# A change to a kernel

A Trainium2 kernel in raw Bass for eight cores. Each change is traced through the code before it is run; then its result is given, and at the end why.

## The kernel

This version passes the check below. Parts that the changes do not touch are left out, as marked.

~~~python
from contextlib import ExitStack
import numpy as np
import concourse.bass as bass
from concourse import mybir
F32 = mybir.dt.float32
ALU = mybir.AluOpType
ACT = mybir.ActivationFunctionType
AX = mybir.AxisListType
P = 128
CORES = 8
IMAGES = 16
IMG = IMAGES // CORES
TOK = 36
T = IMG * TOK
D = 256
C = D // P
HEADS = 16
HD = D // HEADS
PATCH = 768
# ... lines 20 to 26 stand in the diff
MOE = SHARED + ROUTED
EXPERTS, TOP2 = 4, 2
# ... lines 29 to 34 left out
STACKS = [3, 3, 3, 3, 2, 2]
STACK = max(STACKS)
# ... lines 37 to 48 stand in the diff
    at, out = 0, {}
    for name, n in names:
# ... lines 51 to 57 stand in the diff
    for name, n in ROWS.items():
        out[name] = slice(at, at + n)
# ... lines 60 to 74 left out
    last = f"e{EXPERTS - 1}_qkv"
# ... lines 76 to 80 left out
HALF = HEADS // 2
FIRST = P // 2
REST = T - FIRST
QUERIES = HALF + 1
SUMMED = 5
GROUP = 4
SPAN = 5
HALVES = 2
MIX_COLUMNS = 2 * HALVES * 2 * IMG * SPAN + HALVES * IMG * 2 * TOK
assert REST * HEADS == P
K_IDENT = 0
K_BLOCK = K_IDENT + P
# ... lines 93 to 98 left out
K_SHAPE = K_GROUP + GROUP
# ... lines 100 to 113 left out
def mix_places():
    first = np.zeros((P, 2, HALVES, IMG, 2, SPAN), np.float32)
# ... lines 116 to 119 left out
    rest = np.zeros((P, HALVES, IMG, 2 * TOK), np.float32)
# ... lines 121 to 124 left out
def build_tower(nc, patches, weights, biases, rows, residuals, router, gate, be2, constants, out):
    bcol, nbias = bias_columns()
    rowat, nrows = row_places()
    source, place, weight_columns, held = weight_pieces()
    with ExitStack() as ctx:
        def sb(name, shape):
            return ctx.enter_context(nc.sbuf_tensor(name, shape, F32))
        def sem(name):
            return ctx.enter_context(nc.semaphore(name))
        a_bank = [ctx.enter_context(nc.psum_tensor(f"a_bank{i}", [P, BANK], F32)) for i in range(3)]
        s_bank = ctx.enter_context(nc.psum_tensor("s_bank", [P, 2, BANK], F32))
        a_bank += [s_bank[:, 0], s_bank[:, 1]]
        f_bank = [ctx.enter_context(nc.psum_tensor(f"f_bank{i}", [P, BANK], F32)) for i in range(3)]
        w = sb("w", [P, held])
        kc = sb("kc", [P, K_SHAPE])
        bias = sb("bias", [P, nbias])
        row = sb("row", [P, nrows])
        first_row = sb("first_row", [P, P])
# ... lines 143 to 155 left out
        xt = sb("xt", [P, C, T])
        ut = sb("ut", [T, FF])
        hid = sb("hid", [P, FB, T])
        qk = sb("qk", [T, 2 * D])
        den = sb("den", [PADDED, HEADS])
        scratch = sb("scratch", [P, HEADS ** 3])
        taken = [0]
        def part(partitions, *shape):
# ... lines 164 to 169 left out
        xp = part(P, KP, T)
        qk_e = part(T, 2 * D)
        qk_pos = part(T, 2 * D)
# ... lines 173 to 180 stand in the diff
        top = sb("top", [T, 8])
        lim = sb("lim", [T, 1])
        taken[0] = 0
        heads_prod = part(P, QUERIES, HEADS, HD)
        q_sb = part(P, HALF, HD)
        q_rest = part(P, HD)
        hs = part(P, QUERIES, HEADS)
        hlim = part(P, QUERIES)
        heads_o = part(P, QUERIES, HD)
# ... lines 190 to 195 stand in the diff
        xt3 = part(P, C * IMG, STACK, TOK)
        kx = part(P, C, HB, T)
        v_stack = part(STACK * TOK, IMG, D)
# ... lines 199 to 214 left out
        res_rows = late_part(5, EXPERTS, D)
        out_b, gain1, bias1, bias2, gain2 = (res_rows[:, i] for i in range(5))
# ... lines 217 to 225 left out
        mx = sb("mx", [PADDED, HEADS])
        on = sb("on", [PADDED, D])
        ot = sb("ot", [P, C, T])
# ... lines 229 to 247 stand in the diff
        vx_ready, q_t_full, q_t_ready = sem("vx_ready"), sem("q_t_full"), sem("q_t_ready")
# ... lines 249 to 256 stand in the diff
        rest_ready, heads_full, heads_in, heads_exp, heads_out = (
# ... lines 258 to 260 left out
        attn_taken, residual_dma, bias1_ready, x1_gained = (
            sem(n) for n in ("attn_taken", "residual_dma", "bias1_ready", "x1_gained"))
# ... lines 263 to 280 left out
        def weight(name, k, n, cols):
            at = place[name].start + k * n
            return w[:, at + cols.start:at + cols.stop]
        def bc(name, c):
            at = bcol[name][0] + c
            return bias[:, at:at + 1]
        def ident(r, n):
            return kc[r.start:r.stop, K_IDENT + r.start:K_IDENT + r.start + n]
        def qk_banks(e):
            return (f_bank[1], f_bank[0], f_bank[2]) if e == 1 else (a_bank[0], a_bank[1], a_bank[3])
        def up_banks(e):
# ... lines 292 to 297 stand in the diff
        class Tally:
            def __init__(self, eng):
                self.eng, self.n = eng, {}
            def more(self, s, by=1):
                self.n[s.name] = self.n.get(s.name, 0) + by
                self.eng.wait_ge(s, self.n[s.name])
# ... lines 304 to 306 left out
        on_pe, not_on_pe = slice(0, SUMMED), slice(SUMMED, QUERIES)
# ... lines 308 to 310 left out
        def _(sp):
            def load(name):
                sp.dma_start(w[:, place[name]], weights[:, source[name]]).then_inc(w_dma[name], 16)
# ... lines 314 to 331 stand in the diff
                for i in range(IMG):
                    for s in range(STACK):
                        sp.dma_start(v_copies[TOK * s:TOK * (s + 1), i], v_tok[toks_of[i]]).then_inc(ev_dma, 16)
            sp.wait_ge(acc_ready, EXPERTS)
            sp.dma_start(out, acc[:]).then_inc(out_dma, 16)
            sp.wait_ge(out_dma, 16)
        @block.gpsimd
        def _(pool):
# ... lines 340 to 344 left out
            nc.gpsimd.memset(row[:], 0.0).then_inc(row_zero, 1)
            nc.gpsimd.memset(first_row[:], 0.0).then_inc(first_row_zero, 1)
            pool.wait_ge(first_row_zero, 1)
            nc.gpsimd.memset(first_row[0:1], 1.0).then_inc(first_row_set, 1)
            nc.gpsimd.memset(minus_half[:], -0.5).then_inc(half_set, 1)
# ... lines 350 to 356 stand in the diff
                                          .to_broadcast([T, HC])).then_inc(ones_set, 1)
# ... lines 358 to 361 left out
            cube = [P, HALF - SUMMED, HEADS, HD]
            pool.wait_ge(q_copied, 1)
            pool.wait_ge(first_copied, 1)
            nc.gpsimd.tensor_tensor(heads_prod[:, on_pool], q_sb[:, on_pool].unsqueeze(2).to_broadcast(cube),
                                    k_sb.unsqueeze(1).to_broadcast(cube), ALU.mult).then_inc(pool_products, 1)
            pool.wait_ge(first_copied, 2)
# ... lines 368 to 380 stand in the diff
                nc.gpsimd.tensor_tensor(x1_b, z[:], gain1[:, e], ALU.mult).then_inc(x1_gained, 1)
                pool.wait_ge(x1_gained, e + 1)
                pool.wait_ge(bias1_ready, 1)
                nc.gpsimd.tensor_tensor(x1_b, x1_b, bias1[:, e], ALU.add).then_inc(x1_b_ready, 1)
# ... lines 385 to 391 left out
        def _(pe):
            t = Tally(pe)
            def wait_weight(name):
                pe.wait_ge(w_dma[name], 16)
            def project(o, lhs, name, n, cols, kn=C, start=True, stop=True):
                for k in range(kn):
                    last = nc.tensor.matmul(o, lhs[:, k], weight(name, k, n, cols),
                                            start=start and k == 0, stop=stop and k == kn - 1)
                return last
            def transpose_tokens(o, src, n=C):
                for c in range(n):
                    last = nc.tensor.transpose(o[:, T * c:T * (c + 1)], src[:, P * c:P * (c + 1)], ident(tokens, T))
                return last
            def stay_warm(o, wait):
                for _ in range(WARM[wait]):
                    nc.tensor.matmul(o[:, 0:P], zeros[:], zeros[:], start=True, stop=True)
            def add_bias(o, name, cols=slice(None)):
                return nc.tensor.matmul(o, first_row[:, 0:o.shape[0]], row[:, rowat[name]][:, cols], start=True, stop=False)
# ... lines 410 to 412 left out
            def norm_transposed():
                for c in range(C):
                    t.more([norm_ready, norm_ready_act][c])
                    nc.tensor.transpose([a_bank[1], a_bank[3]][c][:, 0:T], z[:, P * c:P * (c + 1)], ident(tokens, T)
# ... lines 417 to 436 stand in the diff
                last = nc.tensor.matmul(total, xt[:, k], weight("tok_w2", k, D, slice(0, D)), start=False, stop=k == C - 1)
            last.then_inc(sum_full, 1)
            qkv_bank = [a_bank[0][0:T, 0:D], f_bank[1][0:T, 0:D], f_bank[2][0:T, 0:D]]
# ... lines 440 to 445 stand in the diff
            for j, full in ((1, qk_full), (2, v_full), (0, qk_full)):
                project(qkv_bank[j], xt, "l0_qkv", 3 * D, slice(D * j, D * (j + 1)), start=False).then_inc(full, 1)
            pe.wait_ge(residual_ready, 1)
# ... lines 449 to 452 left out
            pe.wait_ge(ones_set, IMG * C)
# ... lines 454 to 460 stand in the diff
            for c in range(C):
                pe.wait_ge(kv_ready, c + 1)
                for i in range(IMG):
                    n = [ROW, TOK][i]
# ... lines 465 to 471 stand in the diff
                                           ident(slice(0, PADDED), PADDED))
            last.then_inc(y_t_full, 1)
# ... lines 474 to 510 stand in the diff
            t.more(norm_t_ready, C)
            pe.wait_ge(gates_dma, 16 * 3)
# ... lines 513 to 546 stand in the diff
                add_bias(q_first[r], "l1_qkv_b", f)
            add_bias(k_first, "l1_qkv_b", slice(D, 2 * D))
            add_bias(v_first, "l1_qkv_b", slice(2 * D, 3 * D))
# ... lines 550 to 557 stand in the diff
            project(k_first, x_first, "l1_qkv", 3 * D, slice(D, 2 * D), start=False).then_inc(heads_full, 1)
# ... lines 559 to 564 stand in the diff
                    nc.tensor.matmul(q_rest_bank[r], x_rest[:, k, r], weight("l1_qkv", k, 3 * D, f),
                                     start=False, stop=k == C - 1)
            project(k_rest, x_rest, "l1_qkv", 3 * D, slice(D, 2 * D), start=False).then_inc(heads_full, 1)
            project(v_first, x_first, "l1_qkv", 3 * D, slice(2 * D, 3 * D), start=False).then_inc(heads_full, 1)
            stay_warm(a_bank[3], "scores")
# ... lines 570 to 576 stand in the diff
            sum_products(score_sums)
            pe.wait_ge(rest_step, 1)
            add_bias(v_rest, "l1_qkv_b", slice(2 * D, 3 * D))
            project(v_rest, x_rest, "l1_qkv", 3 * D, slice(2 * D, 3 * D), start=False).then_inc(heads_full, 1)
            pe.wait_ge(residual_ready, 4)
# ... lines 582 to 585 left out
            pe.wait_ge(dve_products, 2)
# ... lines 587 to 593 left out
            def mix(n):
                first = TOK * n // (2 * GROUP)
# ... lines 596 to 633 left out
            def transpose_qk(e):
                pe.wait_ge(eqk_copied, e + 1)
                _, q_t, k_t = qk_banks(e)
                transpose_tokens(k_t, qk[:, D:]).then_inc(eqk_t_full, 1)
                transpose_tokens(q_t, qk).then_inc(eqk_t_full, 1)
            def scores(e):
# ... lines 640 to 680 left out
            def project_out(e):
# ... lines 682 to 685 left out
                for k in range(C):
                    pe.wait_ge(o_t_ready, C * e + k + 1)
                    product = nc.tensor.matmul(o, ot[:, k], weight(f"e{e}_out", k, D, slice(0, D)),
# ... lines 689 to 693 left out
            def up(e, b, first=0, stop=C):
# ... lines 695 to 697 left out
                for k in range(first, stop):
                    pe.wait_ge(x1_ready, C * e + k + 1)
                    product = nc.tensor.matmul(up_banks(e)[0][b][0:T, :], x1[:, k],
# ... lines 701 to 707 left out
            def down(e, first, stop):
                wait_weight(f"e{e}_down")
                o, last = f_bank[1][0:T, 0:D], e == EXPERTS - 1
                for k in range(first, stop):
                    pe.wait_ge([relu_dve, relu_act][k // (FB // 2)], FB // 2 * e + k % (FB // 2) + 1)
                    product = nc.tensor.matmul(o, hid[:, k], weight(f"e{e}_down", k, D, slice(0, D)),
# ... lines 714 to 769 left out
            for e in range(EXPERTS):
# ... lines 771 to 786 left out
                else:
# ... lines 788 to 794 left out
                    down(e, 1, FB)
        @block.scalar
# ... lines 797 to 806 stand in the diff
                return o[:, T * c:T * (c + 1)]
            def scale_chunk():
                t.more(norm_centred)
                act_e.wait_ge(rstd_ready, rstd_of_norm[t.n[norm_centred.name] - 1])
                a.activation(z[:, P:], centred[:, P:], ACT.Identity, scale=rstd[:, 0:1]).then_inc(norm_ready_act, 1)
            def norm_taken(g=None, b=None):
# ... lines 813 to 817 left out
                else:
# ... lines 819 to 827 stand in the diff
                f, bank = slice(D * j, D * (j + 1)), [a_bank[0], f_bank[1]][j][0:T, 0:D]
                act_e.wait_ge(qk_full, n + 1)
                a.activation(qk_e[:, f], bank, ACT.Exp).then_inc(elu_exp, 1)
                a.activation(qk_pos[:, f], bank, ACT.Relu).then_inc(elu_exp, 1)
            act_e.wait_ge(q_t_full, 1)
            a.activation(xt[:].rearrange("p c t -> p (c t)"), a_bank[1][:, 0:C * T], ACT.Copy).then_inc(q_t_ready, 1)
            act_e.wait_ge(y_t_full, 1)
            y_t = a_bank[1][:, 0:C * PADDED].rearrange("p (c r) -> p c r", c=C)
            for i in range(IMG):
# ... lines 837 to 864 stand in the diff
                t.more(norm_t_full)
# ... lines 866 to 872 left out
            act_e.wait_ge(heads_full, 1)
            a.activation(k_sb.rearrange("p a d -> p (a d)"), f_bank[1][:, 0:D], ACT.Copy).then_inc(first_copied, 1)
            act_e.wait_ge(heads_full, 4)
            a.activation(v_sb, f_bank[2][:, 0:D].rearrange("p (a d) -> p d a", d=HD), ACT.Copy).then_inc(first_copied, 1)
# ... lines 877 to 900 left out
            def outputs_t(e):
                act_e.wait_ge(o_t_full, e + 1)
                for c in range(C):
                    o_t = a_bank[3][:, PADDED * c:PADDED * c + ROW * IMG].rearrange("p (i r) -> p i r", r=ROW)[:, :, 0:TOK]
                    a.activation(ot[:, c].rearrange("p (i t) -> p i t", t=TOK), o_t, ACT.Identity,
                                 bias=bc(f"e{e}_bv", c)).then_inc(o_t_ready, 1)
            def affine1(e):
                act_e.wait_ge(z1_t_full, e + 1)
                for c in range(C):
                    a.activation(x1[:, c], features(f_bank[2], c), ACT.Identity, scale=bc(f"e{e}_g1", c),
                                 bias=bc(f"e{e}_be1", c)).then_inc(x1_ready, 1)
# ... lines 912 to 969 left out
        def _(dve):
# ... lines 971 to 973 left out
            def step(ins):
                done[0] += 1
                ins.then_inc(dve_step, 1)
                dve.wait_ge(dve_step, done[0])
            def variance(src, n=0):
                step(v.bn_stats(stats[:], src))
                step(v.bn_aggr(mv[:, n], stats[:]))
                v.tensor_scalar(var_eps[:, n:n + 1], mv[:, n, 1:2], LN_EPS, None, ALU.add).then_inc(var_ready, 1)
# ... lines 982 to 984 left out
            def norm(src):
                v.tensor_scalar(centred[:], src, mv[:, 0, 0:1], None, ALU.subtract).then_inc(norm_centred, 1)
                t.more(norm_centred)
                t.more(rstd_ready)
                v.tensor_scalar(z[:, 0:P], centred[:, 0:P], rstd[:, 0:1], None, ALU.mult).then_inc(norm_ready, 1)
            def norm_taken(g=None, b=None):
# ... lines 991 to 994 left out
                else:
                    v.tensor_copy(xt[:, 1], a_bank[3][:, 0:T]).then_inc(norm_t_ready, 1)
            def select(values, least, first, count, ne, work):
# ... lines 998 to 1003 left out
                step(v.scalar_tensor_tensor(nth, nth, float(count), equal, ALU.is_le, ALU.mult))
                step(v.tensor_tensor(above, above, nth, ALU.add))
# ... lines 1006 to 1013 stand in the diff
            v.tensor_scalar(var_eps[:, 0:1], mv[:, 0, 1:2], 1 + LN_EPS, LN_EPS ** 2, ALU.mult, ALU.add
                            ).then_inc(var_ready, 1)
            v.tensor_scalar(var_eps[:, 1:2], mv[:, 0, 1:2], LN_EPS, None, ALU.add).then_inc(var_ready, 1)
            norm(total)
            v.tensor_copy(h[:], total)
            dve.wait_ge(bias_dma, 16)
            norm_taken("g1", "be1")
            t.more(rstd_ready)
            v.tensor_scalar(xa[:], total, mv[:, 0, 0:1], rstd[:, 1:2], ALU.subtract, ALU.mult).then_inc(residual_ready, 1)
            def elu(j, n):
# ... lines 1024 to 1029 stand in the diff
                v.tensor_scalar(vx[:, :, i, 0:P], f_bank[2][0:T, 0:D].rearrange("p (c f) -> p c f", f=P),
                                kc[tokens, K_IMAGE + i:K_IMAGE + i + 1], None, ALU.mult).then_inc(vx_ready, 1)
# ... lines 1032 to 1053 left out
            v.tensor_copy(h[:], total).then_inc(residual_ready, 1)
            norm_taken()
            dve.wait_ge(router_full, 1)
            v.tensor_reduce(lim[:], a_bank[3][0:T, 0:ROUTED], AX.X, ALU.max, negate=True).then_inc(router_in, 1)
            dve.wait_ge(router_exp, 1)
            step(v.tensor_reduce(lim[:], probs[:], AX.X, ALU.add))
            step(v.reciprocal(lim[:], lim[:]))
            step(v.tensor_scalar(probs[:], probs[:], lim[:, 0:1], None, ALU.mult))
# ... lines 1062 to 1078 stand in the diff
            v.tensor_copy(x_rest[:, 1].rearrange("p (a t) -> p a t", a=HEADS),
                          a_bank[3][:, FIRST:T].unsqueeze(1).to_broadcast([P, HEADS, REST])).then_inc(rest_ready, 1)
            def heads_of(o):
                return o.rearrange("p (a d) -> p a d", d=HD)
# ... lines 1083 to 1086 left out
                                ).then_inc(heads_in, 1)
            def masked(own, values):
# ... lines 1089 to 1101 stand in the diff
                            kc[:, K_ROLE:K_GROUP].unsqueeze(2).to_broadcast(quarter), ALU.mult).then_inc(rest_step, 1)
            dve.wait_ge(rest_step, 1)
# ... lines 1104 to 1113 left out
            dve.wait_ge(heads_full, 5)
            v.tensor_tensor(heads_prod[:, HALF], hs[:, HALF].unsqueeze(1).to_broadcast(square),
# ... lines 1116 to 1125 stand in the diff
            v.tensor_tensor(share, hlim[:, 0:HALF].unsqueeze(2).to_broadcast([P, HALF, GROUP]),
                            group.unsqueeze(1).to_broadcast([P, HALF, GROUP]), ALU.mult)
            step(v.tensor_reduce(heads_o[:, HALF], heads_prod[:, HALF], AX.X, ALU.add))
            v.scalar_tensor_tensor(omask_rest, heads_o[:, HALF].unsqueeze(1).to_broadcast([P, GROUP, HD]), hlim[:, HALF:],
                                   group.unsqueeze(2).to_broadcast([P, GROUP, HD]), ALU.mult, ALU.mult).then_inc(rest_out, 1)
# ... lines 1131 to 1263 left out
def kernel(**inputs):
# ... lines 1265 to 1267 left out
    patches = a["x"].reshape(CORES, IMG, 3, 6, 16, 6, 16).transpose(0, 2, 4, 6, 1, 3, 5).reshape(CORES, KP, P, T)
    patches = patches.transpose(0, 2, 1, 3)
# ... lines 1270 to 1275 left out
    for g, (e, n) in enumerate(UP_GROUPS):
        w[f"moe_up{g}"] = ups[e:e + n].reshape(n * P, D).T
        w[f"moe_down{g}"] = downs[e:e + n].transpose(0, 2, 1).reshape(n * P, D)
    w["l1_qkv"] = np.concatenate([a[f"L1_attn_W{n}"].T for n in "qkv"], axis=1)
# ... lines 1280 to 1286 stand in the diff
        iw, ib = f["in_proj_w"].T, f["in_proj_b"]
# ... lines 1288 to 1291 left out
                    f"e{e}_b1": f["lin1_b"], f"e{e}_g1": f["ln1_w"], f"e{e}_be1": f["ln1_b"]}
# ... lines 1293 to 1299 stand in the diff
        "weights": np.concatenate([chunks(w[n]) for n in source], axis=1),
        "biases": np.concatenate([vectors[n].reshape(k, P).T for n, (_, k) in bcol.items()], axis=1),
# ... lines 1302 to 1317 left out
~~~

## The check

Each version is built for the chip and then run in the instruction-level simulator with its race detector on. The run must end, and the outputs must be finite and agree with the reference within bounds. A version can fail by a data race, a semaphore race, a deadlock, NaN or inf, wrong values, a read of memory that it has not written, or a refusal by the build. The simulator fills memory that was never written with NaN and refuses most reads of bytes that still belong to an earlier tile.

## Change 1, to the kernel above

~~~diff
--- before.py
+++ after.py
@@ -20,7 +20,7 @@
 KP = PATCH // P
 FF = 1024
 FB = FF // P
-W1_PARTS = 3
+W1_PARTS = 2
 KW = KP // W1_PARTS
 BANK = 512
 SHARED, ROUTED, TOPK = 2, 16, 4
@@ -37,12 +37,12 @@
 STACK_AT = [sum(STACKS[:g]) for g in range(len(STACKS))]
 PER_BANK = BANK // P
 UP_GROUPS = [(e, min(PER_BANK, MOE - e)) for e in range(0, MOE, PER_BANK)]
-WARM = {"load": 4, "norm0": 1, "norm1": 4, "norm2": 6, "scores": 1, "heads": 5, "rest": 1, "back": 2,
+WARM = {"load": 7, "half": 2, "norm0": 1, "y": 4, "norm1": 8, "norm2": 6, "scores": 1, "heads": 5, "rest": 1, "back": 2,
         "norm4": 8}
 def softmax_order():
     return [c * HC + b * HB + s for b in range(2) for c in range(C) for s in range(HB)]
 def bias_columns():
-    names = [("tok_b1", C), ("g1", C), ("be1", C), ("g2", C), ("be2", C)]
+    names = [("tok_b1", C), ("g1", C), ("be1", C), ("g2", C), ("be2", C), ("l0_b1", FB)]
     for e in range(EXPERTS):
         names += [(f"e{e}_bq", C), (f"e{e}_bk", C), (f"e{e}_bv", C), (f"e{e}_b1", FB),
                   (f"e{e}_g1", C), (f"e{e}_be1", C)]
@@ -51,7 +51,7 @@
         out[name] = (at, n)
         at += n
     return out, at
-ROWS = {"tok_b2": D, "l0_qkv_b": 3 * D, "l0_out_b": D, "l0_b1": FF, "l0_b2": D, "l1_qkv_b": 3 * D, "l1_out_b": D,
+ROWS = {"tok_b2": D, "l0_qkv_b": 3 * D, "l0_out_b": D, "l0_b2": D, "l1_qkv_b": 3 * D, "l1_out_b": D,
         "gate_b": EXPERTS}
 def row_places():
     at, out = 0, {}
@@ -173,8 +173,7 @@
         vx = part(T, C, IMG, P + HC)
         kv = part(P, C, IMG, P + HC)
         y = part(PADDED, D)
-        act = scratch[0:T, 0:MOE * P].rearrange("p (e f) -> p e f", f=P)
-        act_t = scratch[:, MOE * P:MOE * (P + T)].rearrange("p (e t) -> p e t", t=T)
+        act_t = scratch[:, 0:MOE * T].rearrange("p (e t) -> p e t", t=T)
         probs = sb("probs", [T, ROUTED])
         gates = sb("gates", [T, ROUTED])
         pick = sb("pick", [T, 4, ROUTED])
@@ -190,6 +189,7 @@
         omask = part(P, HALF, GROUP, HD)
         omask_rest = part(P, GROUP, HD)
         share = part(P, HALF, GROUP)
+        pe_prod = heads_prod[:, 0:SUMMED].rearrange("p a b d -> p (a b d)").rearrange("p (s a b) -> p s a b", a=SUMMED, b=HEADS)
         x_first = part(P, C, P)
         x_rest = part(P, C, P)
         taken[0] = 0
@@ -229,19 +229,18 @@
         x1 = sb("x1", [P, C, T])
         acc = sb("acc", [T, D])
         w_dma = {name: sem(f"{name}_dma") for name in source}
-        patch_dma = [sem(f"patch_dma{k}") for k in range(W1_PARTS)]
-        ident_dma, bias_dma, row_dma, gates_dma = (
-            sem(n) for n in ("ident_dma", "bias_dma", "row_dma", "gates_dma"))
+        patch_dma, ident_dma, shape_dma, bias_dma, row_dma, gates_dma = (
+            sem(n) for n in ("patch_dma", "ident_dma", "shape_dma", "bias_dma", "row_dma", "gates_dma"))
         zeros_set, row_zero = sem("zeros_set"), sem("row_zero")
         first_row_zero, first_row_set = sem("first_row_zero"), sem("first_row_set")
         norm_centred, norm_ready, norm_ready_act = sem("norm_centred"), sem("norm_ready"), sem("norm_ready_act")
         norm_t_full, norm_t_ready = sem("norm_t_full"), sem("norm_t_ready")
         sum_full = sem("sum_full")
-        up_full, up_copied, up_t_full, hid_ready = sem("up_full"), sem("up_copied"), sem("up_t_full"), sem("hid_ready")
+        up_full, hid_ready = sem("up_full"), sem("hid_ready")
         var_ready, rstd_ready = sem("var_ready"), sem("rstd_ready")
         residual_ready = sem("residual_ready")
         half_set, dve_step = sem("half_set"), sem("dve_step")
-        tok_full, tok_copied, tok_t_full, tok_ready = (sem(n) for n in ("tok_full", "tok_copied", "tok_t_full", "tok_ready"))
+        tok_full, tok_ready = sem("tok_full"), sem("tok_ready")
         ones_set = sem("ones_set")
         qk_full, v_full = sem("qk_full"), sem("v_full")
         elu_exp, elu_ready = sem("elu_exp"), sem("elu_ready")
@@ -249,8 +248,8 @@
         kv_full, kv_ready, y_full, y_ready = sem("kv_full"), sem("kv_ready"), sem("y_full"), sem("y_ready")
         y_t_full, y_t_ready = sem("y_t_full"), sem("y_t_ready")
         router_full, router_in, router_exp = sem("router_full"), sem("router_in"), sem("router_exp")
-        moe_up_full, moe_gelu, moe_gated = sem("moe_up_full"), sem("moe_gelu"), sem("moe_gated")
-        moe_t_full, moe_t_ready = sem("moe_t_full"), sem("moe_t_ready")
+        moe_up_full, moe_gelu = sem("moe_up_full"), sem("moe_gelu")
+        shared_full, routed_full, routed_summed = sem("shared_full"), sem("routed_full"), sem("routed_summed")
         rest_step = sem("rest_step")
         rest_out, dve_products, pe_sums = sem("rest_out"), sem("dve_products"), sem("pe_sums")
         q_copied, first_copied, pool_products = sem("q_copied"), sem("first_copied"), sem("pool_products")
@@ -292,6 +291,11 @@
             if e + 1 < EXPERTS:
                 return f_bank[0:2], (f_bank[2], f_bank[0])
             return (a_bank[0], a_bank[2]), (f_bank[2], a_bank[1])
+        ffn_bank = [f_bank[1], a_bank[0], f_bank[2], f_bank[0]]
+        def routed_place(r):
+            if r < ROUTED - 2:
+                return [a_bank[0], a_bank[4], a_bank[1], a_bank[3]][r // 2 % 4][0:T, D * (r % 2):D * (r % 2 + 1)]
+            return [a_bank[3], f_bank[0]][r - (ROUTED - 2)][0:T, 0:D]
         rows_of = [slice(ROW * i, ROW * i + TOK) for i in range(IMG)]
         toks_of = [slice(TOK * i, TOK * (i + 1)) for i in range(IMG)]
         tokens = slice(0, T)
@@ -314,18 +318,18 @@
             names = iter(source)
             for k in range(W1_PARTS):
                 load(next(names))
-            sp.dma_start(kc[:], constants).then_inc(ident_dma, 16)
-            load(next(names))
-            sp.dma_start(bias[:], biases).then_inc(bias_dma, 16)
+            sp.dma_start(kc[:, K_IDENT:K_BLOCK], constants[:, K_IDENT:K_BLOCK]).then_inc(ident_dma, 16)
+            for _ in range(2):
+                load(next(names))
+            sp.dma_start(kc[:, K_BLOCK:], constants[:, K_BLOCK:]).then_inc(shape_dma, 16)
             for dst, src in ((rt, router), (gt, gate), (be2_rows, be2)):
                 sp.dma_start(dst[:], src).then_inc(gates_dma, 16)
             for name in names:
                 if name == f"e{EXPERTS - 1}_qkv":
-                    sp.wait_ge(sum_full, 3)
+                    sp.wait_ge(sum_full, 4)
+                    sp.dma_start(res_rows.rearrange("p a b c -> p (a b c)"),
+                                 residuals.rearrange("a b c -> (a b c)").partition_broadcast(T)).then_inc(residual_dma, 16)
                 load(name)
-            sp.wait_ge(sum_full, 4)
-            sp.dma_start(res_rows.rearrange("p a b c -> p (a b c)"),
-                         residuals.rearrange("a b c -> (a b c)").partition_broadcast(T)).then_inc(residual_dma, 16)
             for e in range(1, EXPERTS):
                 sp.wait_ge(ev_copied, e)
                 sp.wait_ge(ev_ready, e)
@@ -350,7 +354,7 @@
             pool.wait_ge(half_set, 1)
             for pad in (qt, on):
                 nc.gpsimd.memset(pad[:], 0.0).then_inc(pads_zero, 1)
-            pool.wait_ge(ident_dma, 16)
+            pool.wait_ge(shape_dma, 16)
             for i in range(IMG):
                 for c in range(C):
                     nc.gpsimd.tensor_copy(vx[:, c, i, P:], kc[tokens, K_IMAGE + i:K_IMAGE + i + 1]
@@ -368,13 +372,13 @@
             pool.wait_ge(heads_exp, 1)
             nc.gpsimd.tensor_tensor(heads_prod[:, on_pool], hs[:, on_pool].unsqueeze(2).to_broadcast(cube),
                                     v_sb.unsqueeze(1).to_broadcast(cube), ALU.mult).then_inc(pool_products, 1)
+            pool.wait_ge(residual_dma, 16)
+            nc.gpsimd.tensor_tensor(bias1, bias1, bias2, ALU.add).then_inc(bias1_ready, 1)
             root()
-            pool.wait_ge(residual_dma, 16)
             pool.wait_ge(norm_ready, 5)
             pool.wait_ge(norm_ready_act, 5)
             for e in range(EXPERTS):
                 nc.gpsimd.tensor_tensor(x_ob[:, e], z[:], out_b[:, e], ALU.add).then_inc(x_ob_ready, 1)
-            nc.gpsimd.tensor_tensor(bias1, bias1, bias2, ALU.add).then_inc(bias1_ready, 1)
             root()
             for e in range(EXPERTS):
                 pool.wait_ge(z1_ready, e + 1)
@@ -417,20 +421,22 @@
                                         ).then_inc(norm_t_full, 1)
             total = a_bank[2][0:T, 0:D]
             pe.wait_ge(zeros_set, 1)
-            stay_warm(a_bank[1], "load")
-            for k in range(KP):
-                if k % KW == 0:
-                    pe.wait_ge(patch_dma[k // KW], 16)
-                    wait_weight(f"tok_w1{k // KW}")
-                last = nc.tensor.matmul(a_bank[0][0:T, 0:D], xp[:, k], w[:, D * k:D * (k + 1)],
-                                        start=k == 0, stop=k == KP - 1)
-            last.then_inc(tok_full, 1)
+            stay_warm(f_bank[0], "load")
+            tok_bank = [a_bank[1], a_bank[0]]
+            pe.wait_ge(patch_dma, 16)
+            for part in range(W1_PARTS):
+                wait_weight(f"tok_w1{part}")
+                for c in range(C):
+                    for k in range(KW * part, KW * (part + 1)):
+                        last = nc.tensor.matmul(tok_bank[c][:, 0:T], w[:, D * k + P * c:D * k + P * (c + 1)], xp[:, k],
+                                                start=k == 0, stop=k == KP - 1)
+                    if part == W1_PARTS - 1:
+                        last.then_inc(tok_full, 1)
+                if part < W1_PARTS - 1:
+                    stay_warm(f_bank[0], "half")
             pe.wait_ge(row_dma, 16)
             pe.wait_ge(first_row_set, 1)
             add_bias(total, "tok_b2")
-            pe.wait_ge(ident_dma, 16)
-            pe.wait_ge(tok_copied, 1)
-            transpose_tokens(a_bank[1], z).then_inc(tok_t_full, 1)
             wait_weight("tok_w2")
             for k in range(C):
                 pe.wait_ge(tok_ready, k + 1)
@@ -440,6 +446,7 @@
             for j in range(3):
                 add_bias(qkv_bank[j], "l0_qkv_b", slice(D * j, D * (j + 1)))
             stay_warm(f_bank[0], "norm0")
+            pe.wait_ge(ident_dma, 16)
             norm_transposed()
             wait_weight("l0_qkv")
             t.more(norm_t_ready, C)
@@ -454,7 +461,6 @@
             for c in range(C):
                 nc.tensor.matmul(s_bank[:, c, 0:IMG * (P + HC)], qk[:, D + P * c:D + P * (c + 1)],
                                  vx[:, c].rearrange("p i f -> p (i f)"), start=True, stop=True).then_inc(kv_full, 1)
-            up_bank = [f_bank[1], a_bank[0]]
             pe.wait_ge(elu_ready, 2)
             transpose_tokens(a_bank[1], qk).then_inc(q_t_full, 1)
             pe.wait_ge(q_t_ready, 1)
@@ -465,7 +471,7 @@
                     last = nc.tensor.matmul(f_bank[0][ROW * i:ROW * i + n, (P + HC) * c:(P + HC) * (c + 1)],
                                             xt[:, c, TOK * i:TOK * i + n], kv[:, c, i], start=True, stop=True)
             last.then_inc(y_full, 1)
-            add_bias(up_bank[0][0:T, :], "l0_b1", slice(0, BANK))
+            stay_warm(f_bank[1], "y")
             pe.wait_ge(y_ready, 1)
             for c in range(C):
                 last = nc.tensor.transpose(a_bank[1][:, PADDED * c:PADDED * (c + 1)], y[:, P * c:P * (c + 1)],
@@ -474,37 +480,34 @@
             wait_weight("l0_out")
             pe.wait_ge(y_t_ready, IMG)
             project(total, xt, "l0_out", D, slice(0, D), start=False).then_inc(sum_full, 1)
-            add_bias(up_bank[1][0:T, :], "l0_b1", slice(BANK, FF))
             stay_warm(f_bank[2], "norm1")
             norm_transposed()
             pe.wait_ge(residual_ready, 2)
             add_bias(total, "l0_b2")
             wait_weight("l0_up")
             t.more(norm_t_ready, C)
-            def ffn_up(b, k):
-                last = nc.tensor.matmul(up_bank[b][0:T, :], xt[:, k], weight("l0_up", k, FF, slice(BANK * b, BANK * (b + 1))),
-                                        start=False, stop=k == C - 1)
-                if k == C - 1:
-                    last.then_inc(up_full, 1)
-            def ffn_transpose(b):
-                pe.wait_ge(up_copied, b + 1)
-                transpose_tokens([f_bank[2], f_bank[0]][b], ut[:, BANK * b:], FB // 2).then_inc(up_t_full, 1)
-            def ffn_down(first, stop):
-                for k in range(first, stop):
-                    pe.wait_ge(hid_ready, k // (FB // 2) + 1)
-                    last = nc.tensor.matmul(total, hid[:, k], weight("l0_down", k, D, slice(0, D)),
-                                            start=False, stop=k == FB - 1)
-                return last
-            for k in range(C):
-                ffn_up(0, k)
-            ffn_up(1, 0)
-            ffn_transpose(0)
-            ffn_up(1, 1)
+            def ffn_up(j):
+                if j >= len(ffn_bank):
+                    pe.wait_ge(hid_ready, j - len(ffn_bank) + 1)
+                for k in range(C):
+                    last = nc.tensor.matmul(ffn_bank[j % len(ffn_bank)][:, 0:T],
+                                            weight("l0_up", k, FF, slice(P * j, P * (j + 1))), xt[:, k],
+                                            start=k == 0, stop=k == C - 1)
+                last.then_inc(up_full, 1)
+            def ffn_down(j):
+                pe.wait_ge(hid_ready, j + 1)
+                return nc.tensor.matmul(total, hid[:, j], weight("l0_down", j, D, slice(0, D)),
+                                        start=False, stop=j == FB - 1)
+            lead = 3
+            for j in range(lead):
+                ffn_up(j)
             add_residual(total, h[:])
             wait_weight("l0_down")
-            ffn_down(0, 2)
-            ffn_transpose(1)
-            ffn_down(2, FB).then_inc(sum_full, 1)
+            for j in range(FB):
+                if j + lead < FB:
+                    ffn_up(j + lead)
+                last = ffn_down(j)
+            last.then_inc(sum_full, 1)
             stay_warm(f_bank[0], "norm2")
             norm_transposed()
             add_residual(total, h[:], start=True)
@@ -513,34 +516,46 @@
             for k in range(C):
                 last = nc.tensor.matmul(a_bank[3][0:T, 0:ROUTED], xt[:, k], rt[:, k], start=k == 0, stop=k == C - 1)
             last.then_inc(router_full, 1)
-            moe_bank = [f_bank[0], f_bank[1], f_bank[2], a_bank[4], a_bank[0]]
-            for g, (_, n) in enumerate(UP_GROUPS):
+            def moe_up(e):
+                g, j = divmod(e, PER_BANK)
+                _, n = UP_GROUPS[g]
                 wait_weight(f"moe_up{g}")
-                project(moe_bank[g][0:T, 0:n * P], xt, f"moe_up{g}", n * P, slice(0, n * P)).then_inc(moe_up_full, 1)
-            moe_t_bank = [a_bank[1], a_bank[3], f_bank[0], f_bank[1], f_bank[2]]
-            def moe_transposed(g):
-                e0, n = UP_GROUPS[g]
-                pe.wait_ge(moe_gated, g + 1)
-                for j in range(n):
-                    last = nc.tensor.transpose(moe_t_bank[g][:, T * j:T * (j + 1)], act[:, e0 + j], ident(tokens, T))
-                last.then_inc(moe_t_full, 1)
-            def moe_down(g):
-                e0, n = UP_GROUPS[g]
+                if e % 2 == 0 and e >= 6:
+                    pe.wait_ge(moe_gelu, e // 2 - 2)
+                for k in range(C):
+                    last = nc.tensor.matmul(f_bank[e // 2 % 3][:, T * (e % 2):T * (e % 2 + 1)],
+                                            weight(f"moe_up{g}", k, n * P, slice(P * j, P * (j + 1))), xt[:, k],
+                                            start=k == 0, stop=k == C - 1)
+                if e % 2:
+                    last.then_inc(moe_up_full, 1)
+            def moe_down(e):
+                g, j = divmod(e, PER_BANK)
+                r = e - SHARED
                 wait_weight(f"moe_down{g}")
-                pe.wait_ge(moe_t_ready, g + 1)
-                for j in range(n):
-                    last = nc.tensor.matmul(total, act_t[:, e0 + j], weight(f"moe_down{g}", j, D, slice(0, D)),
-                                            start=False, stop=e0 + j == MOE - 1)
-                return last
-            for g in range(3):
-                moe_transposed(g)
-            for g in range(len(UP_GROUPS)):
-                if g + 3 < len(UP_GROUPS):
-                    last = moe_down(g)
-                    moe_transposed(g + 3)
-                else:
-                    last = moe_down(g)
-            last.then_inc(sum_full, 1)
+                pe.wait_ge(moe_gelu, e // 2 + 1)
+                if r in (6, ROUTED - 2):
+                    pe.wait_ge(router_exp, 1)
+                if 8 <= r < ROUTED - 2 and r % 2 == 0:
+                    pe.wait_ge(routed_summed, r - 6)
+                if r == ROUTED - 2:
+                    pe.wait_ge(routed_summed, 8)
+                product = nc.tensor.matmul(total if r < 0 else routed_place(r), act_t[:, e],
+                                           weight(f"moe_down{g}", j, D, slice(0, D)),
+                                           start=r >= 0, stop=r >= 0 or e == SHARED - 1)
+                if e == SHARED - 1:
+                    product.then_inc(shared_full, 1)
+                elif r == ROUTED - 1:
+                    product.then_inc(sum_full, 1)
+                elif r >= 0 and (r % 2 or r == ROUTED - 2):
+                    product.then_inc(routed_full, 1)
+            ahead = 6
+            for e in range(ahead):
+                moe_up(e)
+            for e in range(MOE):
+                if e + ahead < MOE:
+                    moe_up(e + ahead)
+                moe_down(e)
+            pe.wait_ge(routed_summed, ROUTED - 4)
             q_first, k_first, v_first = a_bank[0][:, 0:P], f_bank[1][:, 0:D], f_bank[2][:, 0:D]
             halves = [(slice(FIRST * b, FIRST * (b + 1)), slice(P * b, P * (b + 1))) for b in range(2)]
             for r, f in halves:
@@ -550,8 +565,6 @@
             k_rest, q_rest_bank, v_rest = s_bank[:, 1, 0:D], f_bank[0][:, 0:D // 4], f_bank[0][:, 0:D]
             quarters = [(slice(P // 4 * n, P // 4 * (n + 1)), slice(D // 4 * n, D // 4 * (n + 1))) for n in range(4)]
             add_bias(k_rest, "l1_qkv_b", slice(D, 2 * D))
-            for r, f in quarters:
-                nc.tensor.matmul(q_rest_bank[r], first_row[:, r], row[:, rowat["l1_qkv_b"]][:, f], start=True, stop=False)
             norm_transposed()
             wait_weight("l1_qkv")
             t.more(norm_t_ready, C)
@@ -559,6 +572,9 @@
             for r, f in halves:
                 last = project(q_first[r], x_first[:, :, r], "l1_qkv", 3 * D, f, start=False)
             last.then_inc(heads_full, 1)
+            pe.wait_ge(residual_ready, 4)
+            for r, f in quarters:
+                nc.tensor.matmul(q_rest_bank[r], first_row[:, r], row[:, rowat["l1_qkv_b"]][:, f], start=True, stop=False)
             pe.wait_ge(rest_ready, C)
             for k in range(C):
                 for r, f in quarters:
@@ -570,7 +586,7 @@
             def sum_products(o):
                 for n in range(HD):
                     for r in (slice(0, P // 2), slice(P // 2, P)):
-                        last = nc.tensor.matmul(o[r], ident(r, P // 2), heads_prod[r, on_pe, :, n],
+                        last = nc.tensor.matmul(o[r], ident(r, P // 2), pe_prod[r, n].rearrange("p a b -> p (a b)"),
                                                 start=n == 0, stop=n == HD - 1)
                 last.then_inc(pe_sums, 1)
             pe.wait_ge(dve_products, 1)
@@ -797,10 +813,9 @@
         def _(act_e):
             t = Tally(act_e)
             a = nc.scalar
-            for k in range(W1_PARTS):
-                f = slice(KW * k, KW * (k + 1))
-                act_e.dma_start(xp[:, f], patches[:, f]).then_inc(patch_dma[k], 16)
+            act_e.dma_start(xp[:], patches).then_inc(patch_dma, 16)
             nc.scalar.preload_act_table_set("silu_and_others")
+            act_e.dma_start(bias[:], biases).then_inc(bias_dma, 16)
             act_e.wait_ge(row_zero, 1)
             act_e.dma_start(row[0:1], rows.unsqueeze(0)).then_inc(row_dma, 16)
             def features(o, c):
@@ -819,9 +834,9 @@
                     a.activation(xt[:, 0], features(a_bank[1], 0), ACT.Copy).then_inc(norm_t_ready, 1)
                 t.more(norm_t_full)
             act_e.wait_ge(bias_dma, 16)
-            act_e.wait_ge(tok_t_full, 1)
             for c in range(C):
-                a.activation(xt[:, c], features(a_bank[1], c), ACT.Silu, bias=bc("tok_b1", c)).then_inc(tok_ready, 1)
+                act_e.wait_ge(tok_full, c + 1)
+                a.activation(xt[:, c], [a_bank[1], a_bank[0]][c][:, 0:T], ACT.Silu, bias=bc("tok_b1", c)).then_inc(tok_ready, 1)
             norm_taken("g1", "be1")
             nc.scalar.preload_act_table_set("exp_and_others")
             for n, j in enumerate((1, 0)):
@@ -837,28 +852,17 @@
                 a.activation(xt[:, :, toks_of[i]], y_t[:, :, rows_of[i]], ACT.Copy).then_inc(y_t_ready, 1)
             norm_taken("g2", "be2")
             nc.scalar.preload_act_table_set("gelu_and_others")
-            for b in range(2):
-                act_e.wait_ge(up_full, b + 1)
-                a.activation(ut[:, BANK * b:BANK * (b + 1)], [f_bank[1], a_bank[0]][b][0:T, :], ACT.Copy
-                             ).then_inc(up_copied, 1)
-                act_e.wait_ge(up_t_full, b + 1)
-                f = slice(FB // 2 * b, FB // 2 * (b + 1))
-                a.activation(hid[:, f].rearrange("p f t -> p (f t)"), [f_bank[2], f_bank[0]][b][:, 0:FB // 2 * T], ACT.Gelu
-                             ).then_inc(hid_ready, 1)
+            for j in range(FB):
+                act_e.wait_ge(up_full, j + 1)
+                a.activation(hid[:, j], ffn_bank[j % len(ffn_bank)][:, 0:T], ACT.Gelu, bias=bc("l0_b1", j)).then_inc(hid_ready, 1)
+            nc.scalar.preload_act_table_set("exp_and_others")
             norm_taken()
-            nc.scalar.preload_act_table_set("exp_and_others")
             act_e.wait_ge(router_in, 1)
             a.activation(probs[:], a_bank[3][0:T, 0:ROUTED], ACT.Exp, bias=lim[:, 0:1]).then_inc(router_exp, 1)
-            moe_bank = [f_bank[0], f_bank[1], f_bank[2], a_bank[4], a_bank[0]]
-            for g, (e, n) in enumerate(UP_GROUPS):
+            for g in range(MOE // 2):
                 act_e.wait_ge(moe_up_full, g + 1)
-                a.activation(act[:, e:e + n].rearrange("p e f -> p (e f)"), moe_bank[g][0:T, 0:n * P], ACT.Gelu
+                a.activation(act_t[:, 2 * g:2 * g + 2].rearrange("p e t -> p (e t)"), f_bank[g % 3][:, 0:2 * T], ACT.Gelu
                              ).then_inc(moe_gelu, 1)
-            moe_t_bank = [a_bank[1], a_bank[3], f_bank[0], f_bank[1], f_bank[2]]
-            for g, (e, n) in enumerate(UP_GROUPS):
-                act_e.wait_ge(moe_t_full, g + 1)
-                a.activation(act_t[:, e:e + n].rearrange("p e t -> p (e t)"), moe_t_bank[g][:, 0:n * T], ACT.Copy
-                             ).then_inc(moe_t_ready, 1)
             nc.scalar.preload_act_table_set("exp_and_others")
             scale_chunk()
             for c in range(C):
@@ -1006,8 +1010,6 @@
                 return above
             total = a_bank[2][0:T, 0:D]
             v.memset(zeros[:], 0.0).then_inc(zeros_set, 1)
-            dve.wait_ge(tok_full, 1)
-            v.tensor_copy(z[:], a_bank[0][0:T, 0:D]).then_inc(tok_copied, 1)
             t.more(sum_full)
             step(v.bn_stats(stats[:], total))
             step(v.bn_aggr(mv[:, 0], stats[:]))
@@ -1024,6 +1026,7 @@
                 f = slice(D * j, D * (j + 1))
                 dve.wait_ge(elu_exp, 2 * n)
                 v.scalar_tensor_tensor(qk[:, f], qk_e[:, f], 1.0, qk_pos[:, f], ALU.min, ALU.add).then_inc(elu_ready, 1)
+            dve.wait_ge(shape_dma, 16)
             elu(1, 1)
             dve.wait_ge(v_full, 1)
             for i in range(IMG):
@@ -1062,17 +1065,20 @@
             step(v.max(top[:], probs[:]))
             keep = select(probs[:], top[:, TOPK - 1:TOPK], kc[tokens, K_FIRST:K_FIRST + ROUTED], TOPK, ROUTED, pick)
             step(v.tensor_tensor(gates[:], keep, probs[:], ALU.mult))
-            for g, (e, n) in enumerate(UP_GROUPS):
-                dve.wait_ge(moe_gelu, g + 1)
-                first = max(e, SHARED)
-                r = slice(first - SHARED, e + n - SHARED)
-                v.tensor_tensor(act[:, first:e + n], act[:, first:e + n],
-                                gates[:, r].unsqueeze(2).to_broadcast([T, e + n - first, P]), ALU.mult
-                                ).then_inc(moe_gated, 1)
-            t.more(sum_full)
-            variance(total)
-            norm(total)
-            v.tensor_copy(h[:], total).then_inc(residual_ready, 1)
+            dve.wait_ge(shared_full, 1)
+            step(v.tensor_copy(h[:], total))
+            for r in range(ROUTED):
+                if r < ROUTED - 1:
+                    dve.wait_ge(routed_full, min(r // 2 + 1, ROUTED // 2 - 1) + (r == ROUTED - 2))
+                else:
+                    t.more(sum_full)
+                if r:
+                    dve.wait_ge(routed_summed, r)
+                v.scalar_tensor_tensor(h[:], routed_place(r), gates[:, r:r + 1], h[:], ALU.mult, ALU.add
+                                       ).then_inc(residual_ready if r == ROUTED - 1 else routed_summed, 1)
+            dve.wait_ge(residual_ready, 4)
+            variance(h[:])
+            norm(h[:])
             t.more(norm_t_full, C)
             v.tensor_copy(x_first[:, 1].rearrange("p (b t) -> p b t", b=2),
                           a_bank[3][:, 0:FIRST].unsqueeze(1).to_broadcast([P, 2, FIRST])).then_inc(norm_t_ready, 1)
@@ -1089,13 +1095,14 @@
                 cube = [P, own.stop - own.start, GROUP, HD]
                 v.tensor_tensor(omask[:, own], values.unsqueeze(2).to_broadcast(cube),
                                 share[:, own].unsqueeze(3).to_broadcast(cube), ALU.mult).then_inc(heads_out, 1)
-            cube, square, quarter = [P, SUMMED, HEADS, HD], [P, HEADS, HD], [P, HEADS // 4, HD]
+            cube, square, quarter = [P, HD, SUMMED, HEADS], [P, HEADS, HD], [P, HEADS // 4, HD]
             dve.wait_ge(heads_full, 2)
             v.tensor_copy(q_sb.rearrange("p a d -> p (a d)"), a_bank[0][:, 0:P]).then_inc(q_copied, 1)
             dve.wait_ge(q_copied, 1)
             dve.wait_ge(first_copied, 1)
-            v.tensor_tensor(heads_prod[:, on_pe], q_sb[:, on_pe].unsqueeze(2).to_broadcast(cube),
-                            heads_of(f_bank[1][:, 0:D]).unsqueeze(1).to_broadcast(cube), ALU.mult).then_inc(dve_products, 1)
+            v.tensor_tensor(pe_prod, q_sb[:, on_pe].rearrange("p a d -> p d a").unsqueeze(3).to_broadcast(cube),
+                            heads_of(f_bank[1][:, 0:D]).rearrange("p b d -> p d b").unsqueeze(2).to_broadcast(cube),
+                            ALU.mult).then_inc(dve_products, 1)
             dve.wait_ge(heads_full, 3)
             rest_q = heads_prod[:, HALF, 0:HEADS // 4]
             v.tensor_tensor(rest_q, heads_of(f_bank[0][:, 0:D // 4]),
@@ -1116,10 +1123,9 @@
                             heads_of(f_bank[0][:, 0:D]).rearrange("p b d -> p d b"), ALU.mult)
             dve.wait_ge(first_copied, 2)
             dve.wait_ge(heads_exp, 2)
-            cube = [P, SUMMED, HD, HEADS]
-            v.tensor_tensor(heads_prod[:, on_pe], hs[:, on_pe].unsqueeze(2).to_broadcast(cube),
-                            heads_of(f_bank[2][:, 0:D]).rearrange("p b d -> p d b").unsqueeze(1).to_broadcast(cube),
-                            ALU.mult).then_inc(dve_products, 1)
+            cube = [P, HEADS, SUMMED, HD]
+            v.tensor_tensor(pe_prod, hs[:, on_pe].rearrange("p a b -> p b a").unsqueeze(3).to_broadcast(cube),
+                            heads_of(f_bank[2][:, 0:D]).unsqueeze(2).to_broadcast(cube), ALU.mult).then_inc(dve_products, 1)
             step(v.tensor_reduce(hlim, hs, AX.X, ALU.add))
             step(v.reciprocal(hlim, hlim))
             group = kc[:, K_GROUP:K_SHAPE]
@@ -1280,7 +1286,7 @@
     w["l1_out"] = a["L1_attn_Wo"].T
     w["mix_at"] = mix_places()
     vectors = {"tok_b1": a["L0_tok_b1"], "g1": a["L0_attn_g1"], "be1": a["L0_attn_be1"],
-               "g2": a["L0_attn_g2"], "be2": a["L0_attn_be2"]}
+               "g2": a["L0_attn_g2"], "be2": a["L0_attn_be2"], "l0_b1": a["L0_attn_b1"]}
     for e in range(EXPERTS):
         f = {n: a[f"L1_ffn_{n}"][e] for n in ("in_proj_w", "in_proj_b", "out_proj_w", "out_proj_b", "lin1_w", "lin1_b",
                                               "lin2_w", "lin2_b", "ln1_w", "ln1_b")}
@@ -1293,7 +1299,7 @@
     source, _, _, _ = weight_pieces()
     bcol, _ = bias_columns()
     row = {"tok_b2": a["L0_tok_b2"], "l0_qkv_b": a["L0_attn_qkv_b"], "l0_out_b": a["L0_attn_out_b"],
-           "l0_b1": a["L0_attn_b1"], "l0_b2": a["L0_attn_b2"],
+           "l0_b2": a["L0_attn_b2"],
            "l1_qkv_b": np.concatenate([a["L1_attn_bq"], a["L1_attn_bk"], a["L1_attn_bv"]]),
            "l1_out_b": a["L1_attn_bo"], "gate_b": a["L1_ffn_gate_b"]}
     shared = {
~~~

### Trace

1. The hunks in order:
 - `W1_PARTS` 3→2, so `KW` = 3. `WARM` gains "half" and "y". `l0_b1` moves from `ROWS` to the bias columns.
 - `act` goes; `act_t` moves to the start of `scratch`; `pe_prod` is a view of `heads_prod`.
 - Semaphores: one `patch_dma`, a new `shape_dma`, and `shared_full`, `routed_full`, `routed_summed`; the copy and transpose ones go.
 - `ffn_bank` and `routed_place` name banks.
 - SP: `kc` is loaded in two parts; the residual load moves before the `e3_qkv` load.
 - Pool: waits `shape_dma`; the `bias1` add moves up.
 - PE and ACT: token MLP, FFN and MoE up-projections now come out feature-major; routed experts get PSUM places.
 - DVE: sums routed experts into `h`; the head products change layout.
 - Host: `l0_b1` goes to `vectors`.

2. Token projection. For part 0, c = 0 then 1, k = 0..2; for part 1, k = 3..5. Each c has its own bank (a1, a0), so `start=k == 0` of c=1 does not clear c=0's written-bits; the Trainium skill's PSUM page limits that clear to one bank. Output is [128, 72], and `hid`/`xt` layouts match. `tok_full` reaches 1 after a1 is complete, 2 after a0. ACT reads a1 at 1 while PE writes a0: different banks. The later QKV bias into a0 follows `tok_ready` 2, so ACT's read is over. The new `for part` makes `part` local to the PE function only; the allocations are outside it.

3. Constants. Who guarantees `kc` now? PE waits `ident_dma` before `norm_transposed`, its first transpose. Pool waits `shape_dma` before `K_IMAGE`; DVE waits it before `elu(1, 1)` and so before its own `K_IMAGE` use. Later readers on these engines inherit the wait. Bias columns: ACT issues the load, and both ACT and DVE wait `bias_dma` 16. `l0_b1` has 8 columns, reshaped (8, 128), which matches `bc("l0_b1", j)`.

4. FFN. Banks for j = 0..7: f1, a0, f2, f0, f1, a0, f2, f0. Ups 0, 1, 2 go first. At j=0: up(3) has no wait, down(0) waits `hid_ready` 1. At j=1: up(4) into f1 waits `hid_ready` 1, which is gelu 0's read of f1. At j=4: up(7) into f0 waits 4, gelu 3. Down(7) waits 8. ACT's gelu j needs `up_full` j+1, already issued at each point, so no cycle. `total` is a2, untouched by the other starts. Before the first use, f1 and a0 were drained through `elu_ready`, f0 through `y_ready`. The "y" warm-up in f1 comes after `elu_ready` 2 too.

5. MoE ups. The pair e//2 uses f_bank[pair % 3]. Up(6) waits `moe_gelu` 1 (pair 0, f0); up(12) waits 4 (pair 3, f0); up(16) waits 6 (pair 5, f2). ACT's Exp precedes the gelus and needs only `router_in`. Down(e) waits `moe_gelu` e//2+1: down(0) needs 1 with pair 0 already up, down(17) needs 9. The odd expert's start clears bits of the even one's finished columns; the data stay. `act_t` is 18·72 = 1296 columns from 0, over `xp`, `qk_e` or the like, which earlier PE and DVE work has finished with on the path to `moe_up_full`.

6. Routed banks. r = 0..13 go to a0, a0, a4, a4, a1, a1, a3, a3, a0, a0, a4, a4, a1, a1; r=14 to a3, r=15 to f0. Does r=6 overwrite router logits? It waits `router_exp`, after both the DVE reduction and the Exp. r=8 waits `routed_summed` 2 (r = 0, 1 read), r=10 waits 4, r=12 waits 6, r=14 waits 8 (r = 6, 7). r=15 into f0 follows gelu 9, past pair 6.

7. Counts. `routed_full` rises at r = 1, 3, 5, 7, 9, 11, 13, 14, to 8. DVE's waits: r=0→1, r=7→4, r=13→7, r=14→min(8,7)+1 = 8. r=15 uses `sum_full`, whose fourth increment is that matmul. PE's r=8 needs two DVE sums, which need `routed_full` 1, already issued, and gates that depend on the router alone. No cycle. DVE and PE never share a bank: r=9 is complete before `routed_full` 5 lets DVE read a0.

8. Is `h` read stale by a Vector op? `step` follows the copy from `total`; each later sum waits `routed_summed` r, and `residual_ready` 4 is awaited before `variance(h[:])`. The skill's Vector page requires such waits even on one engine, and all are there. PE's old read of `h` in `add_residual` precedes `shared_full`. The instruction takes one PSUM tensor plus `h`, which is legal. `total` then stops at the second shared expert, so `h` = residual + shared, plus gated outputs: the same sum as before.

9. Next layer's banks. `routed_summed` 12 frees a0 (r=9) and a4 (r=11). f1 and f2 were drained by gelus. a1 and a3 are written by `norm_transposed`, after all sums via `norm_ready`; the a3 chunk follows ACT's part of that same norm. f0 holds r=15: the q_rest bias now waits `residual_ready` 4. Closed.

10. SP and Pool. `e3_qkv` now waits `sum_full` 4, which needs the MoE weights. Their position in `source` is in left-out lines; nothing printed puts them behind that name. The residual load keeps its threshold of 4. Pool waits `residual_dma` before `bias1`, and the wait does not depend on later Pool work.

11. Head products. `pe_prod` covers 5·256 = 1280 columns as [16, 5, 16]. First use: [d, a, b] = q[a, d]·k[b, d], PE sums over d. Second: [b, a, d] = hs[a, b]·v[b, d], PE sums over b. Both slices flatten to 80 columns, in the old order (a,b), (a,d). Pool's queries 5..7 lie outside. The second write waits `heads_exp` 2; the lines linking that to `pe_sums` are left out, but the bytes and waits are as before. The output view `score_sums` is also left out; its element count is unchanged.

12. Forecast. No fault was found. The riskiest access is r=15's place in f0 being overwritten by the q_rest bias, closed by `pe.wait_ge(residual_ready, 4)`. What remains is the load order in `source` and unprinted shapes. A pass is expected.

Verdict before the run: it passes the check (chance of passing: 83 in 100).

### Result

The version passed the check.

## Why change 1 passed

A near version failed with a data race:

~~~text
PsumBankConflict: PSUM bank conflict (core 0): DVE READ(f_bank0) and the earlier PE WRITE(f_bank0) both use PSUM bank 5, partitions 0-31, and nothing orders them: the earlier instruction is PE instruction #161 and engine DVE is only synchronized with PE instructions through #155.
Prior Instruction I-486 :  PE Matmult out=[dt.float32@f_bank0_set:[[512, 32], [1, 64]]] in=[dt.float32@row_set+1536:[[2564, 128], [1, 64]], dt.float32@first_row_set:[[128, 128], [1, 32]]] start_tensor_calc=True stop_tensor_calc=False tile_size=(128, 32) tile_position=(0, 0) 
[cut]
~~~

From that version to this one:

~~~diff
--- before.py
+++ after.py
@@ -566,6 +566,4 @@
             quarters = [(slice(P // 4 * n, P // 4 * (n + 1)), slice(D // 4 * n, D // 4 * (n + 1))) for n in range(4)]
             add_bias(k_rest, "l1_qkv_b", slice(D, 2 * D))
-            for r, f in quarters:
-                nc.tensor.matmul(q_rest_bank[r], first_row[:, r], row[:, rowat["l1_qkv_b"]][:, f], start=True, stop=False)
             norm_transposed()
             wait_weight("l1_qkv")
@@ -575,4 +573,7 @@
                 last = project(q_first[r], x_first[:, :, r], "l1_qkv", 3 * D, f, start=False)
             last.then_inc(heads_full, 1)
+            pe.wait_ge(residual_ready, 4)
+            for r, f in quarters:
+                nc.tensor.matmul(q_rest_bank[r], first_row[:, r], row[:, rowat["l1_qkv_b"]][:, f], start=True, stop=False)
             pe.wait_ge(rest_ready, C)
             for k in range(C):
~~~

The easiest place to break is `f_bank[0]`. `routed_place(15)` returns `f_bank[0]`, and the last `scalar_tensor_tensor` on DVE reads it before it raises `residual_ready` to 4. The q_rest bias matmuls write the same bank through `q_rest_bank`, with `start=True`.

The earlier PE wait, `pe.wait_ge(routed_summed, ROUTED - 4)`, covers only the sums through r = 11, so it does not protect r = 15. In this version `pe.wait_ge(residual_ready, 4)` stands directly before the four bias matmuls, after the read that raises it.

The near version issued those matmuls before `norm_transposed()`, without that wait and ahead of the `norm_ready` wait inside `norm_transposed()`, which DVE raises only after the same read. Its message names a DVE read of f_bank0 and the PE matmul whose operands are `first_row` and `row`, 32 partitions by 64 columns: the first of `quarters`. DVE was synchronized with PE only through #155, and the bias is #161. The message's rule is that two engines' accesses to one PSUM bank on the same partitions must be ordered; the PSUM page states the same hazard for the chip.

The wait makes no cycle: the fourth `residual_ready` needs `sum_full` and earlier sums, all issued before it. In the kernel before the change, the last MoE down-projections accumulated into `total`, so the final sum did not read f_bank0.

The trace in hindsight. The forecast was right. Step 9 decided it: "the q_rest bias now waits `residual_ready` 4", and step 12 named the same place as the riskiest.



Step 10 rested on the left-out order of names in `source`, and step 11 on the left-out lines between `heads_exp` and `pe_sums` and on the `score_sums` view. Step 5's account of what lay under `act_t` was a guess ("or the like"). The pass settles these for the simulator only; no chip run is shown.

To carry over. When a change gives a PSUM bank a new late reader, find every later TensorE write to that bank, early bias matmuls included, and check that its wait covers the last read rather than an earlier count of the same sequence.
